# A change to a kernel

A Trainium2 kernel in raw Bass. Each change is traced through the code before it is run; then its result is given, and at the end why.

## The inputs

From the reference program:

~~~python
kernel_name = 'mk_macaron_d2_jaxref_r8_e0b0c8'
~~~

The reference program's inputs, by name, type and shape:

~~~text
L0_attn_x: float32 [4, 512, 128]
L0_attn_wq: float32 [128, 128]
L0_attn_wk: float32 [128, 128]
L0_attn_wv: float32 [128, 128]
L0_attn_out_w: float32 [128, 128]
L0_attn_out_b: float32 [128]
L0_ffn_q_node_w: float32 [15, 128]
L0_ffn_q_node_b: float32 [15]
L0_ffn_q_w1: float32 [16, 128, 64]
L0_ffn_q_b1: float32 [16, 64]
L0_ffn_q_w2: float32 [16, 64, 128]
L0_ffn_q_b2: float32 [16, 128]
L0_ffn_k_node_w: float32 [15, 128]
L0_ffn_k_node_b: float32 [15]
L0_ffn_k_w1: float32 [16, 128, 64]
L0_ffn_k_b1: float32 [16, 64]
L0_ffn_k_w2: float32 [16, 64, 128]
L0_ffn_k_b2: float32 [16, 128]
L0_ffn_v_node_w: float32 [15, 128]
L0_ffn_v_node_b: float32 [15]
L0_ffn_v_w1: float32 [16, 128, 64]
L0_ffn_v_b1: float32 [16, 64]
L0_ffn_v_w2: float32 [16, 64, 128]
L0_ffn_v_b2: float32 [16, 128]
L1_attn_norm_w: float32 [128]
L1_attn_W_in: float32 [128, 512]
L1_attn_conv_w: float32 [256, 4]
L1_attn_conv_b: float32 [256]
L1_attn_W_x: float32 [256, 96]
L1_attn_W_dt: float32 [64, 256]
L1_attn_b_dt: float32 [256]
L1_attn_A_log: float32 [256, 16]
L1_attn_D: float32 [256]
L1_attn_W_out: float32 [256, 128]
L1_ffn_gate_w: float32 [8, 128]
L1_ffn_gate_bias: float32 [8]
L1_ffn_w1: float32 [8, 256, 128]
L1_ffn_w2: float32 [8, 128, 256]
L1_ffn_w3: float32 [8, 256, 128]
L1_ffn_sw1: float32 [256, 128]
L1_ffn_sw2: float32 [128, 256]
L1_ffn_sw3: float32 [256, 128]
~~~

## The kernel

This version passes the check below. Parts that the changes do not touch are left out, as marked.

~~~python
from contextlib import ExitStack
import numpy as np
import concourse.bass as bass
from concourse import mybir
F32 = mybir.dt.float32
F32R = mybir.dt.float32r
BF16 = mybir.dt.bfloat16
ALU = mybir.AluOpType
ACT = mybir.ActivationFunctionType
AX_X = mybir.AxisListType.X
P = 128
T = 512
NT = T // P
# ... lines 14 to 18 left out
EXPERTS, MLPS = 8, 9
MSTEPS = MLPS * 2
HEADS, DH, SLOTS = 16, 8, 6
# ... lines 22 to 24 left out
HALF_ROOT = float(np.sqrt(np.float32(0.5)))
HEAD_SCALE = float(1.0 / np.sqrt(np.float32(DH)))
# ... lines 27 to 32 stand in the diff
QUADS = HEADS // 4
SLOTS_4 = [(0, 0, 4)] + [(qt, h, n) for qt, n in ((1, 2), (2, 1), (3, 1)) for h in range(0, 4, n)]
NS1 = len(SLOTS_4)
# ... lines 36 to 55 stand in the diff
POOL_STAGES = {0: "guess", 3: "rms", 8: "exp 0", 9: "exp 1", 10: "exp 2", 11: "exp 3"}
ACT_STAGES = {5: "high", 8: "exp 0"}
PE_STAGES = {4: "turn", 7: "first", 9: "second", 11: "third", 13: "fourth", 18: "weights"}
# ... lines 59 to 64 left out
SPLITS = ["aw"] + list(range(MLPS)) + ["win"]
# ... lines 66 to 69 left out
ATTEND_AT = {0: [("values", 0)], 1: [("score", 2), ("turn", 1)], 3: [("turn", 2), ("score", 3)],
             5: [("weigh", 0), ("weigh", 1), ("weigh", 2), ("turn", 3)], 7: [("weigh", 3)]}
EXPS = [f"exp {t}" for t in range(NT)]
# ... lines 73 to 79 stand in the diff
        for own, ahead in ((DVE_STAGES, HEAD_DVE_STAGES), (ACT_STAGES, HEAD_ACT_STAGES), (PE_STAGES, HEAD_PE_STAGES)):
            if table is own:
# ... lines 82 to 87 left out
class Signal:
    def __init__(self, sem, kind, per, step=1):
        self.sem, self.kind, self.per, self.step = sem, kind, per, step
        self.made = 0
    def by(self, instruction):
# ... lines 93 to 99 stand in the diff
def program(nc, A, out):
    with ExitStack() as ctx:
        def sb(name, shape, dt=F32, stack=ctx):
            return stack.enter_context(nc.sbuf_tensor(name, shape, dt))
        def sem(name):
            return ctx.enter_context(nc.semaphore(name))
        bank = ctx.enter_context(nc.psum_tensor("bank", [P, 8, T], F32))
# ... lines 107 to 110 left out
        aw = [sb(f"aw_{s}", [P, 5, P], F32R) for s in "hl"]
# ... lines 112 to 118 left out
        owT = sb("owT", [P, P])
# ... lines 120 to 133 left out
        ident = sb("ident", [P, P])
# ... lines 135 to 138 left out
        X = sb("X", [P, BATCHES, NT, P])
        xn = sb("xn", [P, 2, NT, P])
        xT = [sb(f"xT_{s}", [P, 2, T], F32R) for s in "hl"]
# ... lines 142 to 189 left out
        m_t = sb("m_t", [P, 2, T], F32, s)
        m_h = sb("m_h", [P, 3, T], F32, s)
# ... lines 192 to 211 stand in the diff
        n_xp = sb("n_xp", [P, NHALF, T + 4], F32, s)
        n_xc = sb("n_xc", [P, NHALF, T], F32, s)
# ... lines 214 to 228 left out
        stack_dram = nc.dram_tensor("stack_dram", [2, 2, P // 2, HEADS // 2, T], BF16, kind="Internal").ap()
        max_dram = nc.dram_tensor("max_dram", [QUADS, 12, T], BF16, kind="Internal").ap()
        signals = []
        def sig(name, kind, per, step=1):
            signals.append(Signal(sem(name), kind, per, step))
            return signals[-1]
# ... lines 235 to 239 left out
        rows_in = sem("rows_in")
# ... lines 241 to 244 left out
        unit_done = sem("unit_done")
# ... lines 246 to 248 left out
        g_rsq = sig("g_rsq", "unit", 1)
# ... lines 250 to 254 left out
        g_xl = sig("g_xl", "unit", 1)
# ... lines 256 to 287 left out
        w_lo = sig("w_lo", "once", len(SPLITS))
# ... lines 289 to 298 left out
        a_proj = sig("a_proj", "mha", 4)
        a_took = sig("a_took", "mha", 4)
        a_vpr = sig("a_vpr", "mha", 1)
# ... lines 302 to 309 stand in the diff
        a_rld = sig("a_rld", "pair", 1, 16)
        a_s1 = sig("a_s1", "mha", QUADS * NS1)
        a_m1 = sig("a_m1", "mha", QUADS * NS1)
        a_mpt = sig("a_mpt", "mha", QUADS)
        a_mtr = sig("a_mtr", "mha", QUADS)
        a_mok = sig("a_mok", "mha", QUADS)
        a_mwr = sig("a_mwr", "mha", QUADS, 16)
        a_mld = [sig(f"a_mld_{n}", "mha", 2, 16) for n in range(QUADS)]
        a_s2 = sig("a_s2", "mha", NS2)
        a_e2 = sig("a_e2", "mha", NS2)
        a_pv = sig("a_pv", "mha", 4 * NT)
        a_osb = sig("a_osb", "mha", 4)
        a_otr = sig("a_otr", "mha", 4)
        a_norm = sig("a_norm", "mha", 4)
        a_ctr = sig("a_ctr", "mha", 1)
        a_cok = sig("a_cok", "mha", 1)
        a_out = sig("a_out", "mha", 1)
# ... lines 327 to 354 left out
        n_y = sig("n_y", "mamba", 2)
        n_o = sig("n_o", "mamba", 1)
# ... lines 357 to 363 stand in the diff
            if runs_on(u):
                return
# ... lines 366 to 375 left out
        def job_bank(i):
            return (4, 5, 2, 3)[i % 4] if i < RING_OF_4 else 4 + i % 2
        def flat(ap):
            return ap.rearrange("p a b -> p (a b)")
# ... lines 380 to 382 left out
        def _(sp):
            def load(dst, src, signal):
                return sp.dma_start(dst, src).then_inc(signal, 16)
            def batch(b):
                load(X[:, b], A["x"][b].rearrange("t p d -> p t d"), x_in[b])
# ... lines 388 to 393 stand in the diff
            load(stage_rw, A["rw"], early_in)
            tree_weights(0, 0)
            load(stage_b[:], A["bias"], bias_in)
# ... lines 397 to 413 left out
            for n, what in enumerate(SPLITS):
                if n >= 2:
                    sp.wait_ge(w_lo.sem, w_lo.at(0, n - 2))
                src = A[what] if isinstance(what, str) else A["mw"][:, what * MW1:(what + 1) * MW1]
                w_in[n % 2].by(sp.dma_start(split_src(n), src))
# ... lines 419 to 457 stand in the diff
                            sp.wait_ge(m_res.sem, m_res.at(k - 1 + n, 0))
                            b = batch_of(u - 1 + n)
                            load(out[b].rearrange("t p d -> p t d"), X[:, b], x_out)
            sp.wait_ge(x_out, 16 * BATCHES)
        @block.gpsimd
        def _(pool):
# ... lines 464 to 475 left out
            def prologue(u, stage):
                if u == NU:
                    return
                kind, p = UNITS[u]
                k = kth[u]
                if stage == "guess":
                    pool.wait_ge(g_var.sem, g_var.at(u, 0))
                    g_rsq.by(nc.gpsimd.tensor_tensor(y0, ve, half[:, :, 0], ALU.pow))
                if stage == "rms" and kind == "mamba":
                    pool.wait_ge(r_var.sem, r_var.at(k, 0))
                    r_rsq.by(nc.gpsimd.tensor_tensor(y0, ve, half[:, :, 0], ALU.pow))
                if stage in EXPS and kind == "moe" and UNITS[u - 1][0] == "moe":
                    t = EXPS.index(stage)
                    pool.wait_ge(e_sub.sem, e_sub.at(k, 0))
                    e_exp.by(nc.gpsimd.tensor_tensor(gexp[:, t], euler[:, t], glog[:, t], ALU.pow))
# ... lines 491 to 496 stand in the diff
            for t in range(TREES):
# ... lines 498 to 501 left out
            for u, (kind, p) in enumerate(UNITS):
# ... lines 503 to 520 stand in the diff
                    n_bcm.by(nc.gpsimd.tensor_copy(n_bc[32:64], n_mid[64:96]))
# ... lines 522 to 534 left out
        def _(act):
            def bias_part(first, src):
                b_hi.by(act.activation(parts_b[first:P], src[first:P], ACT.Copy))
            def tree_split(t, which):
                act.wait_ge(fw_in[2 * t + which], 16)
# ... lines 540 to 552 left out
            def prologue(u, stage):
                if u == NU:
                    return
                kind, p = UNITS[u]
                k = kth[u]
                if stage == "high":
                    act.wait_ge(g_tr.sem, g_tr.at(u, 0))
                    g_xh.by(act.activation(xT[0][:, p, :], bank[:, 7, :], ACT.Copy,
                                           scale=norm_w if kind == "mamba" else 1.0))
                if stage == "exp 0" and kind == "moe" and UNITS[u - 1][0] != "moe":
                    act.wait_ge(e_sub.sem, e_sub.at(k, 0))
                    for t in range(NT):
                        e_exp.by(act.activation(gexp[:, t], glog[:, t], ACT.Exp))
                if stage in HEAD_PARTS and kind == "mha":
                    side, c = divmod(HEAD_PARTS.index(stage), 3)
                    if c == 0:
                        act.wait_ge(a_rotd.sem, a_rotd.at(k, side))
                    else:
                        act.wait_ge(a_res.sem, a_res.at(k, 2 * side + c - 1))
                    if side == 1 and c == 0:
                        act.wait_ge(a_wr.sem, a_wr.at(k, 5))
                    a_prt.by(act.activation(a_parts[:, c, :], a_rot(p)[0], ACT.Copy))
            def ffn(u, k):
# ... lines 576 to 615 left out
            def probs(k, qt):
                act.wait_ge(f_max.sem, f_max.at(k, qt))
                if qt >= 2:
                    act.wait_ge(f_ptr.sem, f_ptr.at(k, qt - 2))
                f_prob.by(act.activation(f_p[:, qt % 2, :], bank[:, 5, :], ACT.Exp, bias=f_s[:, 1, qt:qt + 1],
                                         scale=LEAF_SCALE, accum_out=f_s[:, 2, qt:qt + 1]))
            def copy_pT(k, qt):
                act.wait_ge(f_ptr.sem, f_ptr.at(k, qt))
                f_pok.by(act.activation(f_pT[:, :, qt * P:(qt + 1) * P],
                                        bank[:, 6, :].rearrange("p (t q) -> p t q", t=NT), ACT.Copy))
            def moe(u, k):
                p = UNITS[u][1]
                for i in range(MSTEPS + 1):
# ... lines 629 to 635 left out
                    hand_over(u, i - MOE_LAG * p)
# ... lines 637 to 672 stand in the diff
                    act.wait_ge(n_in.sem, n_in.at(k, m))
                    n_xps.by(act.activation(n_xp[:, m, 3:3 + T], bank[:, m, :], ACT.Copy))
# ... lines 675 to 709 left out
            def hand_over(u, i):
                if u + 1 < NU:
                    prologue(u + 1, stage_at(ACT_STAGES, i, UNITS[u + 1][0]))
# ... lines 713 to 721 left out
        def _(dve):
# ... lines 723 to 726 left out
            def tree_split(t, which):
                dve.wait_ge(fw_hi.sem, fw_hi.at(0, 2 * t + which))
# ... lines 729 to 744 left out
            def step(ins):
                steps[0] += 1
                ins.then_inc(dve_step, 1)
# ... lines 748 to 760 left out
            def prologue(u, stage):
# ... lines 762 to 771 left out
                if stage == "rows":
                    dve.wait_ge(g_var.sem, g_var.at(u, 0))
                    dve.wait_ge(g_rsq.sem, g_rsq.at(u, 0))
# ... lines 775 to 849 left out
            def add_rows(b, src, scale=1.0):
                return V.scalar_tensor_tensor(flat(X[:, b]), src, scale, flat(X[:, b]), ALU.mult, ALU.add)
# ... lines 852 to 890 left out
            def weighted(k, b):
# ... lines 892 to 895 left out
                for qt in range(NT):
                    ins = V.scalar_tensor_tensor(X[:, b, qt, :], bank[:, 4, qt * P:(qt + 1) * P], f_s[:, 4, qt:qt + 1],
                                                 X[:, b, qt, :], ALU.mult, ALU.add)
                step(ins)
            def score_max(k, qt):
                dve.wait_ge(f_sco.sem, f_sco.at(k, qt))
                step(V.tensor_reduce(f_s[:, 0, qt:qt + 1], bank[:, 5, :], AX_X, ALU.max))
                f_max.by(V.tensor_scalar(f_s[:, 1, qt:qt + 1], f_s[:, 0, qt:qt + 1], -LEAF_SCALE, None, ALU.mult))
            def moe(u, k, p):
# ... lines 905 to 922 left out
            def mixed(k, b):
                dve.wait_ge(m_ytr.sem, m_ytr.at(k, 0))
                m_res.by(add_rows(b, bank[:, 7, :], 0.5))
                dve.wait_ge(m_res.sem, m_res.at(k, 0))
# ... lines 927 to 953 stand in the diff
                                          ALU.mult))
            def rotate(k, p, side, c):
                dve.wait_ge(a_rld.sem, a_rld.at(k // 2, 0))
                dve.wait_ge(a_proj.sem, a_proj.at(k, 2 * side + c))
                if side == 1:
                    dve.wait_ge(a_prt.sem, a_prt.at(k, 2))
                full, other = a_rot(p)
                a_took.by(V.scalar_tensor_tensor((full, other)[c], bank[:, 7, :], HEAD_SCALE if side == 0 else 1.0,
                                                 rope[:, c, :], ALU.mult, ALU.mult))
                if c == 1:
                    dve.wait_ge(a_took.sem, a_took.at(k, 2 * side + 1))
                    a_rotd.by(V.tensor_tensor(full, full, other, ALU.add))
# ... lines 966 to 979 stand in the diff
            def max_parts(k, quad):
                dve.wait_ge(a_m1.sem, a_m1.at(k, quad * NS1 + NS1 - 1))
                step(V.tensor_copy(a_mp[:, quad, :, 0, :], a_mx[:, quad]))
# ... lines 983 to 986 left out
            def mamba(u, k, p):
# ... lines 988 to 993 left out
                for c in range(1, 4):
                    ins = V.scalar_tensor_tensor(n_cv[:, 0, :], n_xp[:, 0, c:c + T], conv_w[:, 0, c:c + 1],
# ... lines 996 to 1045 left out
            def hand_over(u, i):
                if u + 1 < NU:
                    prologue(u + 1, stage_at(DVE_STAGES, i, UNITS[u + 1][0]))
# ... lines 1049 to 1055 left out
        def _(pe):
            mm = nc.tensor.matmul
            pe.wait_ge(early_in, 16 * NEARLY)
            def product(dst, w, x, start=True, stop=True):
                mm(dst, w[0], x[0], start=start, stop=False)
                mm(dst, w[0], x[1], start=False, stop=False)
                return mm(dst, w[1], x[0], start=False, stop=stop)
            def xs(p):
                return [xT[0][:, p, :], xT[1][:, p, :]]
            def rows(dst, src, idn):
                for t in range(NT):
                    ins = nc.tensor.transpose(dst(t), src(t), idn)
                return ins
            def back(b, src):
                return rows(lambda t: bank[:, b, t * P:(t + 1) * P], lambda t: src[:, t * P:(t + 1) * P], ident[:])
            def prologue(u, stage):
                if u == NU:
                    return
                kind, p = UNITS[u]
                k = kth[u]
                if stage == "turn":
                    pe.wait_ge(g_xn.sem, g_xn.at(u, 0))
                    src = xm[p] if kind == "mamba" else xn[:, p]
                    g_tr.by(rows(lambda t: bank[:, 7, t * P:(t + 1) * P], lambda t: src[:, t, :], ident[:]))
                if kind == "ffn":
                    if stage == "first":
                        pe.wait_ge(g_xl.sem, g_xl.at(u, 0))
                        t_sc.by(product(bank[0:96, 7, :], [rw[0][:, 0:96], rw[1][:, 0:96]], xs(p)))
                    if stage == "second":
                        pe.wait_ge(t_bit.sem, t_bit.at(k, 0))
                        t_cnt.by(mm(bank[:, 7, :], tree[:, 0, :], dbit[:], start=True, stop=True))
                    if stage in ("third", "fourth"):
                        t = ("third", "fourth").index(stage) + 1
                        pe.wait_ge(t_sel.sem, t_sel.at(k, t - 1))
                        t_cnt.by(mm(bank[:, 7, :], tree[:, t, :], dbit[:], start=True, stop=True))
                if kind == "mha" and stage in HEAD_ROTATIONS:
                    n = HEAD_ROTATIONS.index(stage)
                    if n == 0:
                        pe.wait_ge(w_lo.sem, w_lo.at(0, SPLITS.index("aw")))
                        pe.wait_ge(g_xl.sem, g_xl.at(u, 0))
                    else:
                        pe.wait_ge(a_took.sem, a_took.at(k, n - 1))
                    a_proj.by(product(bank[:, 7, :], [aw[c][:, n, :] for c in range(2)], xs(p)))
                if kind == "moe":
                    if stage == "first":
                        pe.wait_ge(g_xl.sem, g_xl.at(u, 0))
                        for t in range(NT):
                            x = [xT[c][:, p, t * P:(t + 1) * P] for c in range(2)]
                            ins = product(bank[:, 7, t * EXPERTS:(t + 1) * EXPERTS], x,
                                          [rw[0][:, 96:104], rw[1][:, 96:104]])
                        e_log.by(ins)
                    if stage == "weights":
                        pe.wait_ge(e_prt.sem, e_prt.at(k, 0))
                        tr = bank[0:96, 7, 0:T // 2].bitcast(BF16)
                        e_tr.by(rows(lambda t: tr[:, t * P:(t + 1) * P], lambda t: cparts[:, t, :], identb))
            def ready(u):
                kind, p = UNITS[u]
                pe.wait_ge(g_xl.sem, g_xl.at(u, 0))
# ... lines 1114 to 1161 left out
            def score(k, qt):
                if qt == 0:
                    pe.wait_ge(f_evl.sem, f_evl.at(k, 1))
                else:
                    pe.wait_ge(f_prob.sem, f_prob.at(k, qt - 1))
                f_sco.by(product(bank[:, 5, :], [f_q[c][:, qt * P:(qt + 1) * P] for c in range(2)],
                                 [f_k[c][:] for c in range(2)]))
            def turn(k, qt):
                pe.wait_ge(f_prob.sem, f_prob.at(k, qt))
                if qt:
                    pe.wait_ge(f_pok.sem, f_pok.at(k, qt - 1))
                f_ptr.by(rows(lambda t: bank[:, 6, t * P:(t + 1) * P],
                              lambda t: f_p[:, qt % 2, t * P:(t + 1) * P], ident[:]))
            def weigh(k, qt):
                pe.wait_ge(f_pok.sem, f_pok.at(k, qt))
                pe.wait_ge(f_vok.sem, f_vok.at(k, 0))
                for kt in range(NT):
                    ins = mm(bank[:, 4, qt * P:(qt + 1) * P], f_pT[:, kt, qt * P:(qt + 1) * P], f_v[:, kt, :],
                             start=kt == 0, stop=kt == NT - 1)
                f_pv.by(ins)
            def moe(u, k, p):
                x = xs(p)
                ready(u)
                if k == 0:
                    pe.wait_ge(w_lo.sem, w_lo.at(0, len(SPLITS) - 1))
# ... lines 1187 to 1215 left out
            def rows_of_y(k):
# ... lines 1217 to 1274 stand in the diff
            def bank_free(k, i):
# ... lines 1276 to 1296 stand in the diff
                if job == "turn":
                    pe.wait_ge(a_mpt.sem, a_mpt.at(k, n))
                    tr = bank[0:12, b, 0:T // 2].bitcast(BF16)
                    a_mtr.by(rows(lambda t: tr[:, t * P:(t + 1) * P], lambda t: flat(a_mp[:, n, t]), identb))
# ... lines 1301 to 1306 stand in the diff
                for n in range(4):
                    n_in.by(product(bank[:, n, :], [win[c][:, n, :] for c in range(2)], x))
                pe.wait_ge(n_xps.sem, n_xps.at(k, 1))
                pe.wait_ge(n_fill.sem, n_fill.at(k, 0))
                for c in range(4):
                    ins = mm(bank[:, 5, :], taps[:, c, :], n_xp[:, 1, c:c + T], start=c == 0, stop=c == 3)
                n_cvp.by(ins)
                for m in range(2):
                    pe.wait_ge(n_sil.sem, n_sil.at(k, 2 + m))
                    ins = mm(bank[0:96, 4, :], wx[:, m, :], n_xc[:, m, :], start=m == 0, stop=m == 1)
# ... lines 1317 to 1341 left out
                for t in range(NT):
                    for m in range(2):
                        ins = mm(bank[:, 6, t * P:(t + 1) * P], n_db[:, m, t * P:(t + 1) * P], wout[:, m, :],
                                 start=m == 0, stop=m == 1)
                n_o.by(ins)
            def hand_over(u, i):
                if u + 1 < NU:
                    prologue(u + 1, stage_at(PE_STAGES, i, UNITS[u + 1][0]))
# ... lines 1350 to 1354 left out
        for signal in signals:
            signal.whole()
def constants():
# ... lines 1358 to 1362 left out
    rope = np.stack([np.concatenate([cos, cos]), np.concatenate([-sin, sin])], 1)
# ... lines 1364 to 1394 left out
        for _ in range(3):
# ... lines 1396 to 1402 left out
    for n, part in enumerate(parts(slopes)):
# ... lines 1404 to 1406 left out
    for n, part in enumerate(parts(-slopes[:, None] * pos[None, :])):
# ... lines 1408 to 1454 left out
    for at, name in ((13, "conv_b"), (15, "b_dt"), (17, "D")):
        col[:, at:at + 2] = a[f"L1_attn_{name}"].reshape(NHALF, P).T
    d["gate_b"] = np.broadcast_to(a["L1_ffn_gate_bias"], (P, EXPERTS))
    d.update(fw1=fw1.reshape(P, -1), fw2=fw2.reshape(P, -1), bias=bias, rw=rw, col=col, mw=mw.reshape(P, -1), mw2=mw2)
# ... lines 1459 to 1475 left out
~~~

## The check

Each version is built for the chip and then run in the instruction-level simulator with its race detector on. The run must end, and the outputs must be finite and agree with the reference within bounds. A version can fail by a data race, a semaphore race, a deadlock, NaN or inf, wrong values, a read of memory that it has not written, or a refusal by the build. The simulator fills memory that was never written with NaN and refuses most reads of bytes that still belong to an earlier tile. The race detector takes semaphore waits and drains, with what follows from them, as order. Queue order serves between TensorE's matmuls and transposes, except in the row-tile case below; on another engine it does not order a compute instruction's write after an earlier compute instruction's read, whatever the distance. It also counts as data races, when nothing orders them, two engines on one PSUM bank and 32-partition quadrant, reads included; two matmuls from different row tiles of one tiling mode into one bank and quadrant; and two Pool instructions in which different Q7 cores both read or both write the same 16 partitions, the cores being counted from each operand's start partition. A wait on an engine's compute instruction covers its earlier compute instructions. Most reads of SBUF or PSUM bytes last written under another tensor's name are refused, padding included.

## Change 1, to the kernel above

~~~diff
--- before.py
+++ after.py
@@ -27,6 +27,7 @@
 LAYERS = ["ffn", "mha", "ffn", "moe", "mamba", "moe"]
 UNITS = [(kind, slot) for _ in range(PAIRS) for kind in LAYERS for slot in range(2)]
 PER_PAIR = 2 * len(LAYERS)
+UNITS_OF_HEADS = [u for u, (kind, _) in enumerate(UNITS) if kind == "mha"]
 COUNT = {kind: sum(1 for u in UNITS if u[0] == kind) for kind in LAYERS}
 COUNT["unit"], COUNT["pair"], COUNT["once"] = len(UNITS), PAIRS, 1
 PART_RUNS = [(0, 3, 0), (3, 2, 1), (5, 1, 2)]
@@ -36,20 +37,39 @@
 STEPS_4 = 2 * NT
 NS2 = QUADS * STEPS_4
 def heads_plan():
-    early, rate = NS1 + 11, 1.5
-    jobs = [("slot", n) for n in range(QUADS * NS1)]
-    for quad in range(QUADS):
-        jobs.insert((quad + 1) * NS1 + quad + 2, ("turn", quad))
-    plan = {-1: jobs[:early]}
-    for step in range(NS2):
-        at = [int(early + rate * (step + n)) for n in range(2)]
-        plan[step] = jobs[at[0]:at[1]]
+    def maxima(x):
+        jobs = [("slot", x, n) for n in range(QUADS * NS1)]
+        for quad in range(QUADS):
+            jobs.insert((quad + 1) * NS1 + quad + 2, ("turn", x, quad))
+        return jobs
+    plan = {step: [] for step in range(-1, 2 * NS2 + 1)}
+    first, second = maxima(0), maxima(1)
+    plan[-1] = [("vals", 0, 0)] + first[:NS1 + 11]
+    first = first[NS1 + 11:]
+    for step in range(2 * NS2):
+        count = int(1.5 * (step + 1)) - int(1.5 * step)
+        plan[step] += first[:count]
+        first = first[count:]
+        if step == NEXT_VALUES:
+            plan[step].append(("vals", 1, 0))
+        for start, stop, count in NEXT_MAXIMA:
+            if start <= step < stop:
+                plan[step] += second[:count]
+                second = second[count:]
+        x, quad = divmod(step // STEPS_4 - 1, QUADS)
         if step % STEPS_4 == 5 and step > STEPS_4:
-            plan[step].append(("rows", step // STEPS_4 - 1))
-    plan[NS2] = [("rows", QUADS - 1)]
+            plan[step].append(("rows", x, quad))
+        if step == NS2 + 7:
+            plan[step].append(("ctr", 0, 0))
+        if step == NS2 + 9:
+            plan[step].append(("out", 0, 0))
+    plan[2 * NS2] = [("rows", 1, QUADS - 1), ("ctr", 1, 0), ("out", 1, 0)]
+    assert not first and not second
     return plan
+NEXT_VALUES = 12
+NEXT_MAXIMA = [(21, 29, 2), (29, 37, 1), (37, 49, 2)]
 HEADS_PLAN = heads_plan()
-RING_OF_4 = len(HEADS_PLAN[-1]) - 8
+RING_OF_4 = len(HEADS_PLAN[-1]) - 9
 HEADS_JOBS = [job for step in sorted(HEADS_PLAN) for job in HEADS_PLAN[step]]
 DVE_STAGES = {0: "stats", 2: "rows", 4: "rms", 6: "low", 8: "first", 10: "second", 12: "third",
               14: "fourth", 15: "ranks", 16: "combine", 17: "row"}
@@ -73,7 +93,7 @@
 HEAD_PARTS = [f"{side} {c}" for side in "qk" for c in range(3)]
 HEAD_ROTATIONS = ["first", "second", "k first", "k second"]
 HEAD_RESIDUALS = ["third", "fourth", "k rest", "k last"]
-HEAD_LAG = 11
+HEAD_LAG = {0: -6, 1: 11}
 def stage_at(table, i, kind):
     late = ("turn", "high", "low")
     if kind == "mha" and table is not POOL_STAGES:
@@ -93,7 +113,7 @@
         self.made += 1
         instruction.then_inc(self.sem, self.step)
     def at(self, k, i):
-        assert 0 <= k * self.per + i and i < self.per and k < COUNT[self.kind]
+        assert 0 <= k * self.per + i < self.per * COUNT[self.kind]
         return (k * self.per + i + 1) * self.step
     def whole(self):
         assert self.made == self.per * COUNT[self.kind], (self.made, self.per, self.kind)
@@ -192,20 +212,29 @@
         m_yT = sb("m_yT", [P, T], F32, s)
         s.close()
         s = ExitStack()
-        a_q = sb("a_q", [P, HEADS // 2, T], BF16, s)
-        a_k = sb("a_k", [P, HEADS, T], BF16, s)
         a_v = sb("a_v", [P, NT, HEADS, 32], F32, s)
         a_p = sb("a_p", [P, 4, 2, T], F32, s)
-        rope = sb("rope", [P, 2, T], F32, s)
+        a_q1 = sb("a_q1", [P, HEADS // 4, T], BF16, s)
+        a_k1 = sb("a_k1", [P, HEADS // 2, T], BF16, s)
         a_o = sb("a_o", [P, T], F32, s)
         a_mx = sb("a_mx", [P, QUADS, NT, 4], F32, s)
         a_mr = sb("a_mr", [P, NT, 4], F32, s)
         a_mp = sb("a_mp", [P, QUADS, NT, 3, 4], BF16, s)
         a_rec = sb("a_rec", [P, NT, 4], F32, s)
+        sb("f_end", [P, 352], F32, s)
+        a_q0 = sb("a_q0", [P, HEADS // 4, T], BF16, s)
+        a_k0 = sb("a_k0", [P, HEADS // 2, T], BF16, s)
+        rope = sb("rope", [P, 2, T], F32, s)
+        a_vs = sb("a_vs", [P, NT, P], F32, s)
+        a_qs, a_ks = (a_q0, a_q1), (a_k0, a_k1)
         s.close()
         a_parts = R[:, 0]
         a_rows = R[:, 1, 0:2].rearrange("p a t -> p (a t)").bitcast(F32).rearrange("p (t f) -> p t f", t=NT)
         a_mT = R[0:12, 1, 2]
+        def q_of(h):
+            return a_qs[h // 8][:, h % 8 // 2, :]
+        def k_of(h):
+            return a_ks[h // 8][:, h % 8, :]
         def a_rot(p):
             return [xn[:, b].rearrange("p t d -> p (t d)") for b in (p, 1 - p)]
         s = ExitStack()
@@ -302,8 +331,10 @@
         a_rotd = sig("a_rotd", "mha", 2)
         a_prt = sig("a_prt", "mha", 6)
         a_res = sig("a_res", "mha", 4)
-        a_fill = sig("a_fill", "pair", 3)
-        a_vok = sig("a_vok", "mha", 1)
+        a_fill = sig("a_fill", "pair", 5)
+        a_vst = sig("a_vst", "mha", 1)
+        a_vok = sig("a_vok", "mha", 2)
+        a_fin = sig("a_fin", "mha", 1)
         a_wr = sig("a_wr", "mha", 12, 16)
         a_ldq = [sig(f"a_ldq_{n}", "mha", 1, 16) for n in range(2)]
         a_ldk = [sig(f"a_ldk_{n}", "mha", 2, 16) for n in range(2)]
@@ -357,7 +388,7 @@
         kth = [sum(1 for v in UNITS[:u] if v[0] == UNITS[u][0]) for u in range(len(UNITS))]
         NU = len(UNITS)
         def runs_on(u):
-            return UNITS[u] in (("ffn", 0), ("moe", 0))
+            return UNITS[u] in (("ffn", 0), ("moe", 0), ("mha", 0))
         def done_before(u):
             return 4 * sum(not runs_on(v) for v in range(u))
         def unit_end(eng, u):
@@ -388,6 +419,24 @@
             def tree_weights(t, which):
                 load(stage_fw[:, t, which, :], A[("fw1", "fw2")[which]][:, t * M1 * P:(t + 1) * M1 * P],
                      fw_in[2 * t + which])
+            def head_rows(k, side):
+                sp.wait_ge(a_prt.sem, a_prt.at(k, 3 * side + 2))
+                if k % 2 == 1:
+                    for n in range(2):
+                        sp.wait_ge(a_ldq[n].sem, a_ldq[n].at(k - 1, 0))
+                        sp.wait_ge(a_ldk[n].sem, a_ldk[n].at(k - 1, 1))
+                for slot, n, part in PART_RUNS:
+                    for odd in range(2):
+                        src = a_parts[64 * odd:64 * odd + 64]
+                        src = src[:, part:part + 1].to_broadcast([64, n, T]) if side == 0 else src[:, 0:n]
+                        dst = stack_dram[side, odd, DH * slot:DH * (slot + n)]
+                        a_wr.by(sp.dma_start(dst.rearrange("(c d) h t -> (d h) c t", c=n), src))
+            def half_rows(k, n):
+                sp.wait_ge(a_wr.sem, a_wr.at(k, 11))
+                pairs = slice(4 * n, 4 * n + 4)
+                a_ldq[n].by(sp.dma_start(a_qs[n][:], stack_dram[0].rearrange("o r h t -> (o r) h t")[:, pairs]))
+                for odd in range(2):
+                    a_ldk[n].by(sp.dma_start(a_ks[n][64 * odd:64 * odd + 64, odd::2], stack_dram[1, odd][:, pairs]))
             batch(0)
             for dst, name in ((col, "col"), (ident, "ident"), (tree, "tree")):
                 load(dst[:], A[name], early_in)
@@ -419,39 +468,36 @@
             for u, (kind, p) in enumerate(UNITS):
                 k = kth[u]
                 if kind == "mha":
-                    if k % 2 == 0:
+                    if p == 0:
                         sp.wait_ge(unit_done, done_before(u))
-                    else:
-                        sp.wait_ge(a_s2.sem, a_s2.at(k - 1, NS2 - 1))
-                    sp.wait_ge(a_wr.sem, a_wr.at(k, 11))
-                    if k == 0:
-                        sp.wait_ge(rows_in, 64)
-                    for n in range(2):
-                        pairs = slice(4 * n, 4 * n + 4)
-                        a_ldq[n].by(sp.dma_start(a_q[:, pairs], stack_dram[0].rearrange("o r h t -> (o r) h t")[:, pairs]))
-                        for odd in range(2):
-                            a_ldk[n].by(sp.dma_start(a_k[64 * odd:64 * odd + 64, 8 * n + odd:8 * n + 8:2],
-                                                     stack_dram[1, odd][:, pairs]))
+                        half_rows(k, 1)
                     for quad in range(QUADS):
                         sp.wait_ge(a_mok.sem, a_mok.at(k, quad))
+                        if p == 1:
+                            sp.wait_ge(a_mld[quad].sem, a_mld[quad].at(k - 1, 1))
                         a_mwr.by(sp.dma_start(max_dram[quad], a_mT))
                         sp.wait_ge(a_mwr.sem, a_mwr.at(k, quad))
                         for odd in range(2):
                             r = 64 * odd + MAX_ROW
-                            a_mld[quad].by(sp.dma_start(a_q[r:r + 3, 2 * quad:2 * quad + 2],
+                            a_mld[quad].by(sp.dma_start(a_qs[quad // 2][r:r + 3, 2 * (quad % 2):2 * (quad % 2) + 2],
                                                   max_dram[quad].rearrange("(c h o) t -> o c h t", c=3, o=2)[odd]))
-                if u + 1 < NU and UNITS[u + 1][0] == "mha":
+                        if p == 0 and quad in (1, 2):
+                            head_rows(k + 1, quad - 1)
+                        if p == 0 and quad == 3:
+                            sp.wait_ge(a_s2.sem, a_s2.at(k, NS2 // 2 - 1))
+                            half_rows(k + 1, 0)
+                        if p == 1 and quad == 0:
+                            sp.wait_ge(a_s2.sem, a_s2.at(k - 1, NS2 - 1))
+                            half_rows(k, 1)
+                if kind == "ffn" and u + 1 < NU and UNITS[u + 1][0] == "mha":
                     k = kth[u + 1]
-                    if k % 2 == 0:
-                        a_rld.by(sp.dma_start(rope[:], A["rope"]))
+                    a_rld.by(sp.dma_start(rope[:], A["rope"]))
                     for side in range(2):
-                        sp.wait_ge(a_prt.sem, a_prt.at(k, 3 * side + 2))
-                        for slot, n, part in PART_RUNS:
-                            for odd in range(2):
-                                src = a_parts[64 * odd:64 * odd + 64]
-                                src = src[:, part:part + 1].to_broadcast([64, n, T]) if side == 0 else src[:, 0:n]
-                                dst = stack_dram[side, odd, DH * slot:DH * (slot + n)]
-                                a_wr.by(sp.dma_start(dst.rearrange("(c d) h t -> (d h) c t", c=n), src))
+                        head_rows(k, side)
+                    if k == 0:
+                        sp.wait_ge(rows_in, 64)
+                        sp.wait_ge(w_lo.sem, w_lo.at(0, len(SPLITS) - 1))
+                    half_rows(k, 0)
                 if kind == "moe" and u % PER_PAIR >= PER_PAIR - 2:
                     if p == 1:
                         for n in range(2):
@@ -491,6 +537,10 @@
             def hand_over(u, i):
                 if u + 1 < NU:
                     prologue(u + 1, stage_at(POOL_STAGES, i, UNITS[u + 1][0]))
+            def blank(pair, n):
+                for odd in range(2):
+                    other = a_ks[n][64 * (1 - odd):64 * (1 - odd) + 64, odd::2]
+                    a_fill.by(nc.gpsimd.memset(other.bitcast(F32), 0.0))
             prologue(0, "guess")
             pool.wait_ge(bias_in, 32)
             pool.wait_ge(b_hi.sem, b_hi.at(0, 2))
@@ -503,18 +553,26 @@
                 k = kth[u]
                 if kind == "ffn":
                     prologue(u + 1, "guess")
+                    if u + 1 < NU and UNITS[u + 1][0] == "mha":
+                        if k == 1:
+                            pool.wait_ge(w_lo.sem, w_lo.at(0, len(SPLITS) - 1))
+                        blank(kth[u + 1] // 2, 0)
                 if kind == "moe":
                     for i in range(MSTEPS):
                         hand_over(u, i - MOE_LAG * p)
                 if kind == "mha":
-                    if k % 2 == 0:
-                        for odd in (1, 0):
-                            other = a_k[64 * (1 - odd):64 * (1 - odd) + 64, odd::2]
-                            a_fill.by(nc.gpsimd.memset(other.bitcast(F32), 0.0))
-                            pool.wait_ge(a_fill.sem, a_fill.at(k // 2, 1 - odd))
-                    prologue(u + 1, "guess")
-                    if k % 2 == 0:
+                    if p == 0:
+                        blank(k // 2, 1)
                         a_fill.by(nc.gpsimd.memset(a_v[:, :, :, DH:32], 1.0))
+                        prologue(u + 1, "guess")
+                    pool.wait_ge(a_vst.sem, a_vst.at(k, 0))
+                    for n, heads in enumerate((slice(0, 12), slice(12, 16))):
+                        if p == 1:
+                            pool.wait_ge(a_pv.sem, a_pv.at(k - 1, (11, 15)[n]))
+                        a_vok.by(nc.gpsimd.tensor_copy(
+                            a_v[:, :, heads, 0:DH], a_vs[:].rearrange("p t (h d) -> p t h d", d=DH)[:, :, heads]))
+                    if p == 1:
+                        prologue(u + 1, "guess")
                 if kind == "mamba":
                     n_fill.by(nc.gpsimd.memset(n_xp[:, :, 0:3], 0.0))
                     pool.wait_ge(n_mids.sem, n_mids.at(k, 0))
@@ -637,36 +695,51 @@
                 act.wait_ge(m_s2.sem, m_s2.at(k, MSTEPS - 1))
                 m_y.by(act.activation(m_yT[:], bank[:, 6, :], ACT.Copy))
             def mha(u, k):
-                hand_over(u, 5)
-                max_rows(k, 0)
+                p = UNITS[u][1]
+                if p == 0:
+                    for job, x, n in HEADS_PLAN[-1]:
+                        head_job(k, job, n)
+                        if job == "vals":
+                            hand_over(u, 5)
                 for s_ in range(NS2):
-                    g, kt = s_ // (2 * NT), s_ // 2 % NT
-                    w = T - kt * P
+                    at = NS2 * p + s_
+                    w = T - s_ // 2 % NT * P
                     act.wait_ge(a_s2.sem, a_s2.at(k, s_))
-                    if s_ >= 4:
-                        act.wait_ge(a_pv.sem, a_pv.at(k, (s_ - 4) // 2))
+                    if at >= 4:
+                        act.wait_ge(a_pv.sem, a_pv.at(k - p, (at - 4) // 2))
                     b = 2 * (s_ % 2)
                     a_e2.by(act.activation(a_p[:, s_ % 4, :, 0:w], bank[:, b:b + 2, 0:w], ACT.Exp))
-                    if s_ % 8 == 3 and g >= 1:
-                        heads_out(k, g - 1)
-                    for job, n in HEADS_PLAN[s_]:
-                        if job == "turn":
-                            max_rows(k, n)
-                    if s_ > HEAD_LAG + 5:
-                        hand_over(u, s_ - HEAD_LAG)
-                heads_out(k, 3)
-                act.wait_ge(a_ctr.sem, a_ctr.at(k, 0))
-                a_cok.by(act.activation(a_o[:], bank[:, 0, :], ACT.Copy))
-            def max_rows(k, quad):
-                act.wait_ge(a_mtr.sem, a_mtr.at(k, quad))
-                if quad >= 1:
-                    act.wait_ge(a_mwr.sem, a_mwr.at(k, quad - 1))
-                b = job_bank(HEADS_JOBS.index(("turn", quad)))
-                a_mok.by(act.activation(a_mT, bank[0:12, b, 0:T // 2].bitcast(BF16), ACT.Copy))
-            def heads_out(k, g):
-                act.wait_ge(a_pv.sem, a_pv.at(k, NT * g + NT - 1))
-                if g >= 1:
-                    act.wait_ge(a_otr.sem, a_otr.at(k, g - 1))
+                    if at % 8 == 3 and at >= 8:
+                        heads_out(k - p, at // 8 - 1)
+                    for job, x, n in HEADS_PLAN[at]:
+                        head_job(k - p + x, job, n)
+                    if s_ >= HEAD_LAG[p] + 5 and s_ >= 1:
+                        hand_over(u, s_ - HEAD_LAG[p])
+                if p == 1:
+                    heads_out(k - 1, 2 * QUADS - 1)
+                    for job, x, n in HEADS_PLAN[2 * NS2]:
+                        head_job(k, job, n)
+            def head_job(k, job, n):
+                b = job_bank(HEADS_JOBS.index((job, k % 2, n)))
+                if job == "turn":
+                    act.wait_ge(a_mtr.sem, a_mtr.at(k, n))
+                    if n >= 1 or k % 2 == 1:
+                        act.wait_ge(a_mwr.sem, a_mwr.at(k, n - 1))
+                    a_mok.by(act.activation(a_mT, bank[0:12, b, 0:T // 2].bitcast(BF16), ACT.Copy))
+                if job == "vals":
+                    act.wait_ge(a_vpr.sem, a_vpr.at(k, 0))
+                    if k % 2 == 1:
+                        act.wait_ge(a_vok.sem, a_vok.at(k - 1, 1))
+                    a_vst.by(act.activation(flat(a_vs[:]), bank[:, b, :], ACT.Copy))
+                if job == "ctr":
+                    act.wait_ge(a_ctr.sem, a_ctr.at(k, 0))
+                    a_cok.by(act.activation(a_o[:], bank[:, b, :], ACT.Copy))
+            def heads_out(k, quad):
+                act.wait_ge(a_pv.sem, a_pv.at(k, NT * quad + NT - 1))
+                if quad == QUADS:
+                    act.wait_ge(a_out.sem, a_out.at(k, 0))
+                elif quad >= 1:
+                    act.wait_ge(a_otr.sem, a_otr.at(k, quad - 1))
                 a_osb.by(act.activation(a_o[:], bank[:, 6, :], ACT.Copy))
             def mamba(u, k):
                 for m in range(2):
@@ -927,27 +1000,28 @@
             def mha(u, k, p):
                 b = batch_of(u)
                 V.tensor_tensor(X[:, b], X[:, b], out_b[:].unsqueeze(1).to_broadcast([P, NT, P]), ALU.add)
-                hand_over(u, 0)
-                dve.wait_ge(a_vpr.sem, a_vpr.at(k, 0))
-                a_vok.by(V.tensor_copy(a_v[:, :, :, 0:DH], bank[:, 6, :].rearrange("p (t h d) -> p t h d", t=NT, d=DH)))
-                hand_over(u, 2)
-                for n, (job, which) in enumerate(HEADS_PLAN[-1]):
-                    head_job(k, job, which)
-                    if n == 4:
-                        hand_over(u, 6)
+                if p == 0:
+                    hand_over(u, 0)
+                    hand_over(u, 2)
+                    for n, (job, x, which) in enumerate(HEADS_PLAN[-1]):
+                        head_job(k, job, which, b)
+                        if n == 5:
+                            hand_over(u, 6)
                 for s_ in range(NS2):
-                    for job, which in HEADS_PLAN[s_]:
-                        head_job(k, job, which)
-                    if s_ >= HEAD_LAG + 7:
-                        hand_over(u, s_ - HEAD_LAG)
-                normalise(k, QUADS - 1)
-                dve.wait_ge(a_out.sem, a_out.at(k, 0))
-                add_rows(b, bank[:, 2, :])
+                    for job, x, which in HEADS_PLAN[NS2 * p + s_]:
+                        head_job(k - p + x, job, which, b - p + x)
+                    if s_ >= HEAD_LAG[p] and s_ >= 1:
+                        hand_over(u, s_ - HEAD_LAG[p])
+                if p == 1:
+                    for job, x, which in HEADS_PLAN[2 * NS2]:
+                        head_job(k, job, which, b)
             def normalise(k, g):
                 dve.wait_ge(a_otr.sem, a_otr.at(k, g))
-                if g >= 1:
+                if g >= 1 or k % 2 == 1:
                     dve.wait_ge(a_norm.sem, a_norm.at(k, g - 1))
-                src = bank[:, job_bank(HEADS_JOBS.index(("rows", g))), :].rearrange("p (t c w) -> p t c w", t=NT, c=4)
+                if g == 0 and k % 2 == 1:
+                    dve.wait_ge(a_ctr.sem, a_ctr.at(k - 1, 0))
+                src = bank[:, job_bank(HEADS_JOBS.index(("rows", k % 2, g))), :].rearrange("p (t c w) -> p t c w", t=NT, c=4)
                 step(V.reciprocal(a_rec[:], src[:, :, :, DH]))
                 a_norm.by(V.tensor_tensor(a_rows[:, :, 32 * g:32 * g + 32].rearrange("p t (c d) -> p t c d", d=DH),
                                           src[:, :, :, 0:DH], a_rec[:].unsqueeze(3).to_broadcast([P, NT, 4, DH]),
@@ -966,14 +1040,18 @@
             def residual(k, p, side, c):
                 dve.wait_ge(a_prt.sem, a_prt.at(k, 3 * side + c))
                 a_res.by(V.tensor_tensor(a_rot(p)[0], a_rot(p)[0], a_parts[:, c, :], ALU.subtract))
-            def head_job(k, job, n):
+            def head_job(k, job, n, batch):
                 if job == "rows":
                     normalise(k, n)
+                if job == "out":
+                    dve.wait_ge(a_out.sem, a_out.at(k, 0))
+                    a_fin.by(add_rows(batch, bank[:, job_bank(HEADS_JOBS.index((job, k % 2, n))), :]))
+                    dve.wait_ge(a_fin.sem, a_fin.at(k, 0))
                 if job == "slot":
                     quad, (qt, h0, nh) = n // NS1, SLOTS_4[n % NS1]
                     w = (qt + 1) * P
                     dve.wait_ge(a_s1.sem, a_s1.at(k, n))
-                    src = bank[:, job_bank(HEADS_JOBS.index((job, n))), 0:nh * w].rearrange("p (h w) -> p h w", w=w)
+                    src = bank[:, job_bank(HEADS_JOBS.index((job, k % 2, n))), 0:nh * w].rearrange("p (h w) -> p h w", w=w)
                     a_m1.by(V.tensor_reduce(a_mx[:, quad, qt, h0:h0 + nh], src, AX_X, ALU.max, negate=True))
                     if n % NS1 == NS1 - 1:
                         max_parts(k, quad)
@@ -1217,58 +1295,53 @@
                 pe.wait_ge(m_y.sem, m_y.at(k, 0))
                 m_ytr.by(back(7, m_yT))
             def mha(u, k, p):
-                x = xs(p)
-                ready(u)
-                for t in range(NT):
-                    ins = product(bank[:, 6, t * P:(t + 1) * P], [xT[c][:, p, t * P:(t + 1) * P] for c in range(2)],
-                                  [aw[c][:, 4, :] for c in range(2)])
-                a_vpr.by(ins)
-                pe.wait_ge(a_fill.sem, a_fill.at(k // 2, 1))
-                rows_of_half(k, 0)
-                for n, (job, which) in enumerate(HEADS_PLAN[-1]):
-                    head_job(k, job, which)
-                    if n == 1:
-                        hand_over(u, 4)
-                for s_ in range(NS2 + 3):
+                if p == 0:
+                    ready(u)
+                    pe.wait_ge(a_fill.sem, a_fill.at(k // 2, 3))
+                    for n, (job, x, which) in enumerate(HEADS_PLAN[-1]):
+                        head_job(k, job, which)
+                        if n == 2:
+                            hand_over(u, 4)
+                for s_ in range(NS2 + 3 * p):
+                    at = NS2 * p + s_
                     if s_ < NS2:
                         g, kt, pair = s_ // (2 * NT), s_ // 2 % NT, s_ % 2
                         w = T - kt * P
                         if s_ % STEPS_4 == 0:
                             pe.wait_ge(a_mld[g].sem, a_mld[g].at(k, 1))
-                        if s_ >= 2:
+                        if at >= 2:
                             pe.wait_ge(a_e2.sem, a_e2.at(k, s_ - 2))
                         for n in range(2):
                             h = 4 * g + 2 * pair + n
                             b = 2 * (s_ % 2) + n
-                            mm(bank[:, b, 0:w], a_k[:, h, kt * P:(kt + 1) * P], a_q[:, h // 2, kt * P:T],
+                            mm(bank[:, b, 0:w], k_of(h)[:, kt * P:(kt + 1) * P], q_of(h)[:, kt * P:T],
                                start=True, stop=False)
                             ins = mm(bank[:, b, 0:P], identb, mask_kq, start=False, stop=True)
                         a_s2.by(ins)
-                        for job, which in HEADS_PLAN[s_]:
-                            head_job(k, job, which)
-                    if s_ >= 3 and s_ % 2 == 1:
-                        q_ = (s_ - 3) // 2
-                        g, kt = divmod(q_, NT)
-                        pe.wait_ge(a_e2.sem, a_e2.at(k, 2 * q_ + 1))
-                        if kt == 0 and g >= 1:
-                            pe.wait_ge(a_osb.sem, a_osb.at(k, g - 1))
-                        if q_ == 0:
-                            pe.wait_ge(a_vok.sem, a_vok.at(k, 0))
-                            pe.wait_ge(a_fill.sem, a_fill.at(k // 2, 2))
-                        for c in range(4):
-                            ring = (2 * q_ + c // 2) % 4
-                            ins = mm(bank[32 * c:32 * c + 32, 6, kt * P:T], a_v[:, kt, 4 * g + c, :],
-                                     a_p[:, ring, c % 2, 0:T - kt * P], start=kt == 0, stop=kt == NT - 1)
-                        a_pv.by(ins)
-                    if s_ > HEAD_LAG + 6:
-                        hand_over(u, s_ - HEAD_LAG)
-                head_job(k, "rows", QUADS - 1)
-                pe.wait_ge(a_norm.sem, a_norm.at(k, 3))
-                a_ctr.by(rows(lambda t: bank[:, 0, t * P:(t + 1) * P], lambda t: a_rows[:, t, :], ident[:]))
-                pe.wait_ge(a_cok.sem, a_cok.at(k, 0))
-                for t in range(NT):
-                    ins = mm(bank[:, 2, t * P:(t + 1) * P], a_o[:, t * P:(t + 1) * P], owT[:], start=True, stop=True)
-                a_out.by(ins)
+                        for job, x, which in HEADS_PLAN[at]:
+                            head_job(k - p + x, job, which)
+                    if at >= 3 and at % 2 == 1:
+                        weigh_heads(k - p, (at - 3) // 2)
+                    if s_ > HEAD_LAG[p] and 1 <= s_ < NS2:
+                        hand_over(u, s_ - HEAD_LAG[p])
+                if p == 1:
+                    for job, x, which in HEADS_PLAN[2 * NS2]:
+                        head_job(k, job, which)
+            def weigh_heads(k, tile):
+                quad, kt = divmod(tile, NT)
+                x, g = divmod(quad, QUADS)
+                pe.wait_ge(a_e2.sem, a_e2.at(k, 2 * tile + 1))
+                if kt == 0 and quad >= 1:
+                    pe.wait_ge(a_osb.sem, a_osb.at(k, quad - 1))
+                if tile == 0:
+                    pe.wait_ge(a_fill.sem, a_fill.at(k // 2, 4))
+                if kt == 0 and g in (0, 3):
+                    pe.wait_ge(a_vok.sem, a_vok.at(k + x, g // 3))
+                for c in range(4):
+                    ring = (2 * tile + c // 2) % 4
+                    ins = mm(bank[32 * c:32 * c + 32, 6, kt * P:T], a_v[:, kt, 4 * g + c, :],
+                             a_p[:, ring, c % 2, 0:T - kt * P], start=kt == 0, stop=kt == NT - 1)
+                a_pv.by(ins)
             def rows_of_half(k, n):
                 pe.wait_ge(a_ldq[n].sem, a_ldq[n].at(k, 0))
                 pe.wait_ge(a_ldk[n].sem, a_ldk[n].at(k, 1))
@@ -1276,21 +1349,28 @@
                 if i < RING_OF_4:
                     i -= 2
                 if i >= 2:
-                    job, n = HEADS_JOBS[i - 2]
-                    signal = {"slot": a_m1, "turn": a_mok, "rows": a_norm}[job]
-                    pe.wait_ge(signal.sem, signal.at(k, n))
+                    job, x, n = HEADS_JOBS[i - 2]
+                    signal = {"slot": a_m1, "turn": a_mok, "rows": a_norm, "vals": a_vst, "ctr": a_cok, "out": a_fin}[job]
+                    pe.wait_ge(signal.sem, signal.at(k + x, n))
             def head_job(k, job, n):
-                i = HEADS_JOBS.index((job, n))
+                i = HEADS_JOBS.index((job, k % 2, n))
                 b = job_bank(i)
-                bank_free(k, i)
+                bank_free(k - k % 2, i)
+                if job == "vals":
+                    pe.wait_ge(g_xl.sem, g_xl.at(UNITS_OF_HEADS[k], 0))
+                    p = k % 2
+                    for t in range(NT):
+                        ins = product(bank[:, b, t * P:(t + 1) * P], [xT[c][:, p, t * P:(t + 1) * P] for c in range(2)],
+                                      [aw[c][:, 4, :] for c in range(2)])
+                    a_vpr.by(ins)
                 if job == "slot":
                     quad, (qt, h0, nh) = n // NS1, SLOTS_4[n % NS1]
-                    if quad == 2 and n % NS1 == 0:
-                        rows_of_half(k, 1)
+                    if n % (2 * NS1) == 0:
+                        rows_of_half(k, quad // 2)
                     w = (qt + 1) * P
                     for c in range(nh):
                         h = 4 * quad + h0 + c
-                        mm(bank[:, b, c * w:(c + 1) * w], a_q[:, h // 2, qt * P:(qt + 1) * P], a_k[:, h, 0:w],
+                        mm(bank[:, b, c * w:(c + 1) * w], q_of(h)[:, qt * P:(qt + 1) * P], k_of(h)[:, 0:w],
                            start=True, stop=False)
                         ins = mm(bank[:, b, c * w + qt * P:(c + 1) * w], identb, mask_qk, start=False, stop=True)
                     a_s1.by(ins)
@@ -1301,6 +1381,14 @@
                 if job == "rows":
                     pe.wait_ge(a_osb.sem, a_osb.at(k, n))
                     a_otr.by(back(b, a_o))
+                if job == "ctr":
+                    pe.wait_ge(a_norm.sem, a_norm.at(k, QUADS - 1))
+                    a_ctr.by(rows(lambda t: bank[:, b, t * P:(t + 1) * P], lambda t: a_rows[:, t, :], ident[:]))
+                if job == "out":
+                    pe.wait_ge(a_cok.sem, a_cok.at(k, 0))
+                    for t in range(NT):
+                        ins = mm(bank[:, b, t * P:(t + 1) * P], a_o[:, t * P:(t + 1) * P], owT[:], start=True, stop=True)
+                    a_out.by(ins)
             def mamba(u, k, p):
                 x = xs(p)
                 ready(u)
~~~

### Trace

1. Hunks, in order.
- `UNITS_OF_HEADS`: unit index of each mha unit.
- `heads_plan`: one plan for both units of a pair, jobs `(job, x, n)`, new jobs vals, ctr, out; `RING_OF_4` becomes length minus 9.
- `HEAD_LAG` per slot; `Signal.at` lets `i` go past `per`.
- SBUF: `a_q`, `a_k` split into halves; new `a_vs`, `f_end`; `rope` moved.
- Signals: `a_fill` 5 per pair, `a_vok` 2, new `a_vst`, `a_fin`.
- `runs_on` includes ("mha", 0), so no barrier inside a pair.
- SP: `head_rows`, `half_rows`, issued earlier.
- Pool: `blank`, copy of `a_vs` into `a_v`.
- ACT, DVE, PE: `mha` and `head_job` follow the plan; vals, ctr, out use `job_bank`.

2. Does the plan empty? NS1 = 1+2+4+4 = 11, NS2 = 32, 48 jobs per unit. `plan[-1]` holds 1+22 = 23 jobs, so `RING_OF_4` = 14, as before (22−8). The other 26 go at 1,2,1,2 per step and end at step 17. `second`: 8·2 + 8·1 + 12·2 = 48. The assertion holds.

3. Positions. In a list of 48 the turns sit at 13, 25, 37 and, by insertion at 49 into 47 items, at 47. Unit 0: turn 0 in `plan[-1]`, turn 1 at step 2, turn 2 (16th remaining; 16 are taken by step 10) at step 10, turn 3 at step 17. Unit 1: items 0–15 on steps 21–28, turn 0 at 27; items 16–23 on steps 29–36; item 24 is slot 23, item 25 turn 1, both step 37; slot 22 is item 23, step 36; turn 2 at 43, turn 3 at 48.

4. Signal counts. `a_fill`: two, two and one memset give 5. `a_vok`: 2. `a_osb`: at = 11, 19, …, 59 gives 7, plus the last, 8 per pair. `a_pv`: at = 3…65 odd gives 32. `a_wr`: 2 sides × 6. These match `whole()`.

5. Is there a cycle through SP? PE slot 0 of unit 1 (step 21) waits `a_ldq[0]` of k+1, issued after `a_s2.at(k, 15)`, quad 3 of unit 0 (step 17) and `head_rows(k+1, 1)`; the stage tables deciding when `a_prt.at(k+1, 5)` arrives are left out. Slot 22 (step 36) waits `half_rows(k, 1)`, issued after turn 0 (step 27) and `a_s2.at(k - 1, 31)`. `a_mld[1]` of unit 1 is needed at step 40, turn at 37; quads 2 and 3 at 48 and 56, turns at 43 and 48. Every printed producer precedes its consumer.

6. Shared DMA semaphores. `a_wr.at(k, 5)` on ACT is met before side-1 writes exist, since those wait `a_prt.at(k, 5)`. k+1 writes wait `a_prt` of k+1, and SP has already waited `a_wr.at(k, 11)`. In the second unit of a pair, `a_ldq`, `a_ldk` of k−1 are waited at full count in `head_rows`; `a_mld[quad].at(k - 1, 1)` precedes the new loads. Each wait counts only its own group.

7. Reload of `a_q0`/`a_k0` for unit 1: last readers are score steps 0–15, and `sp.wait_ge(a_s2.sem, a_s2.at(k, NS2 // 2 - 1))` covers them. For `a_q1`/`a_k1`, `a_s2.at(k - 1, NS2 - 1)` does the same. The max rows of unit 1, quad 0 follow turn 0, which follows slots that waited `rows_of_half`.

8. `a_v`. Pool's copy of heads 0–11 waits `a_pv.at(k - 1, 11)`, the last tile of quad 2, heads 12–15 wait tile 15. PE reads after `a_vok.at(k + x, g // 3)`. `a_vs` is rewritten after `a_vok.at(k - 1, 1)`. Pool touches SBUF only; ACT reads PSUM. Operands are legal.

9. Pool neighbours at p == 0. The memset of `a_v[..., DH:32]` and the copy to `0:DH` write disjoint bytes from partition 0, the same cores on the same partitions.

10. `blank`. The old code had `pool.wait_ge(a_fill.sem, ...)` after each memset; it is gone. With odd = 0 the memset writes `a_ks[n][64:128, 0::2]`, with odd = 1 `a_ks[n][0:64, 1::2]`. These two share no partition. Counted from each operand's start partition, partitions 64–79 are written by core 0 in the odd = 0 memset.

11. Neighbours of those memsets. At p == 0, `blank(k // 2, 1)` is followed at once by `nc.gpsimd.memset(a_v[:, :, :, DH:32], 1.0)`, which starts at partition 0, so partitions 64–79 are written by core 4. No wait stands between: the first memset of `a_k1[64:128]`, the second of `a_k1[0:64]`, then `a_v`. Different cores write the same 16 partitions in two Pool instructions without order, which the check counts as a race. The old code waited for both memsets before "guess" and the `a_v` memset. The Trainium skill, "GPSIMD Engine Reference", states that consecutive Pool instructions form no barrier between the Q7 cores, so queue order gives nothing here.

12. The same pattern occurs earlier. In the ffn unit before mha, `prologue(u + 1, "guess")` writes `y0`, then `blank(…, 0)` writes partitions 64–127 from core 0. At `k == 1` only `w_lo` is waited, which is not a Pool signal of that instruction as far as the printed lines go; for later pairs no wait at all stands between. The shape of `y0` is left out, so this case is not counted as certain. Also unordered: `blank(…, 0)` on partitions 64–127 against `blank(…, 1)` and the `a_v` memset, unless the unit barrier, whose body is left out, covers it.

13. `half_rows(k, 0)` and `blank(…, 0)` now write during the second ffn unit, at addresses set by `f_end` (352·4 = 1408 bytes). Whether they clear the ffn buffers rests on left-out allocations. The extra space is `a_vs` 2048 plus 1408 bytes; the total cannot be formed.

14. `a_o` and banks. `heads_out` for quad 4 waits `a_out.at(k, 0)`: at = 43, out at step 41. The ctr copy waits `a_ctr`, which follows the PE transposes of rows 3 (step 37). `bank_free` waits the reader two jobs back for every job kind, `a_fin` included. In DVE `mha` for p == 1 the bias add on `X[:, b]` precedes `add_rows` at step 64 with many waits on later DVE signals between. These close.

15. Weighing. The plan, counts and cross-engine waits close on printed lines. The removed Pool self-wait leaves the `a_k1[64:128]` memset and the `a_v` memset unordered on every schedule, in the first mha unit, and possibly the guess and `blank(…, 0)` pair before it. Aliasing in step 13, a deadlock from unseen stage tables and space remain possible only. The forecast is a data race on Pool.

Verdict before the run: it fails with a data race (chance of passing: 20 in 100).

### Result

The version failed with a data race.

~~~text
RaceCondition: Serialization hazard (Pool instruction with Q7 core 0 writing SBUF partitions 64-79 then Pool instruction with Q7 core 4 writing SBUF partitions 64-79): the earlier instruction is Pool instruction #21 and engine Pool is only synchronized with Pool instructions through #20 when the current instruction issues; two Q7 cores both reading, or both writing, the same 16 SBUF partitions at the same time can corrupt data and hang the Pool engine (seen on trn2 hardware). Make the Pool engine wait for the earlier instruction's completion before it issues the current one.
Earlier instruction:
I-341 :  PL Memset wait:S[unit_done]>=4 out=[dt.float32@a_k1_set+131072:[[2048, 64], [512, 4], [1, 256]]] mode=Const constant=0  update:S[a_fill]++1
Current instruction:
I-343 :  PL Memset out=[dt.float32@a_v_set+8:[[2048, 128], [32, 64], [1, 24]]] mode=Const constant=1065353216  update:S[a_fill]++1
~~~

## Trying a fix

Steps 10 and 11 already found it. I-341 is the first memset of `blank(k // 2, 1)`, with Q7 core 0 on partitions 64-79; I-343 is the `a_v` memset, with core 4 on them. Pool is ordered only through #20, and I-341 is #21. `blank` lacks the old `a_fill` waits, as step 12 suspects for half 0.

~~~diff
--- before.py
+++ after.py
@@ -539,7 +539,8 @@
                     prologue(u + 1, stage_at(POOL_STAGES, i, UNITS[u + 1][0]))
             def blank(pair, n):
-                for odd in range(2):
+                for odd in (1, 0):
                     other = a_ks[n][64 * (1 - odd):64 * (1 - odd) + 64, odd::2]
                     a_fill.by(nc.gpsimd.memset(other.bitcast(F32), 0.0))
+                    pool.wait_ge(a_fill.sem, a_fill.at(pair, 2 * n + 1 - odd))
             prologue(0, "guess")
             pool.wait_ge(bias_in, 32)
~~~

The memset that starts at partition 0 now goes first, and its wait covers all earlier Pool work, the guess included. The wait after the memset at partition 64 orders that one before `a_v`. Indices 0 to 3 fall to the two halves and 4 to `a_v`, so `a_fill` keeps its count of 5, and each wait is on an increment already issued. Aliasing with left-out buffers or a later fault of the joined plan remains possible, yet passing is more likely. Chance of passing: 70 in 100.

The patched version passed the check.

The run confirms that the waits in `blank` close the fault and that `a_fill` still counts 5; the patched version was not run on a chip. The patch cures the fault. It gives up the overlap of the two memsets of a half, which share no partition. For half 0 the first wait also orders the "guess" write before the memset at partition 64; no run tested that, or the swapped order, alone.

## Why change 1 failed

The rule comes from the check: cores are counted from each operand's start partition, and two different cores may not both write the same 16 partitions without order, even on disjoint bytes of different tensors. Before the change, the completion wait after each memset protected these lines. The message reports corruption and hangs on trn2. The Trainium skill, "GPSIMD Engine Reference", agrees that Pool queue order does not order the cores.

The trace in hindsight. One sentence is wrong: step 14 says that `bank_free` waits the reader two jobs back. That holds from job 14 on. Jobs 4 to 13 wait for the reader four jobs back, which fits the ring of four banks, and jobs 0 to 3 wait for none there. The conclusion of the step stands. Steps 10 and 11 decided the case.

Step 12 rested on the left-out shape of `y0` and the barrier body. The patched version orders its "guess" pair through the first wait in `blank`; the failing run did not report that pair. The message's `unit_done` wait, with Pool synchronized up to the instruction before the first memset of half 1, shows that `blank(…, 0)` was already ordered before it there. Of the later pairs that the step lists, only the one with the `a_v` memset could be this hazard. The memset of `blank(…, 0)` on partitions 64-127 has the same start partition as one memset of `blank(…, 1)` and shares no partition with the other.

Steps 5 and 13 rested on left-out stage tables and allocations. The patched version keeps the lines they doubt, apart from the order and waits in `blank`, and it passed, so the deadlock, aliasing and space doubts raise nothing in the build or simulator.

To carry over. When Pool instructions are moved or a Pool self-wait is removed, compare the start partitions of Pool operands, writes with writes and reads with reads, and not only in adjacent instructions: here another memset stood between the two. Where different cores get the same 16 partitions, look for a wait that orders the earlier instruction's completion before the later one, directly or through another engine, even if the tensors are different.
